# A change to a kernel

A Trainium2 kernel in Tile for eight cores. Each change is traced through the code before it is run; then its result is given, and at the end why.

## The inputs

From the reference program:

~~~python
kernel_name = 'mk_flamingo_gated_d1_seqx_r4_3bbf6c'
~~~

The reference program's inputs, by name, type and shape, before any split over the cores:

~~~text
x: bfloat16 [16, 256, 256]
ctx_1024: bfloat16 [16, 256, 256]
g_xattn: bfloat16 [1]
g_ffn: bfloat16 [1]
L0_xattn_Wq: bfloat16 [256, 256]
L0_xattn_bq: bfloat16 [256]
L0_xattn_Wk: bfloat16 [256, 256]
L0_xattn_bk: bfloat16 [256]
L0_xattn_Wv: bfloat16 [256, 256]
L0_xattn_bv: bfloat16 [256]
L0_xattn_Wo: bfloat16 [256, 256]
L0_xattn_bo: bfloat16 [256]
L0_ffn_w_router: bfloat16 [256, 8]
L0_ffn_w1: bfloat16 [8, 256, 512]
L0_ffn_w3: bfloat16 [8, 256, 512]
L0_ffn_w2: bfloat16 [8, 512, 256]
L0_ffn_ws1: bfloat16 [256, 512]
L0_ffn_ws3: bfloat16 [256, 512]
L0_ffn_ws2: bfloat16 [512, 256]
~~~

## The kernel

This version passes the check below.

~~~python
import math
from concourse import mybir
import concourse.bass as bass
from concourse.replica_groups import get_cc_xor_peer_info
dt = mybir.dt
AF = mybir.ActivationFunctionType
ALU = mybir.AluOpType
AX = mybir.AxisListType
BF, F32 = dt.bfloat16, dt.float32
WIDTH = ((128,) * 8, (128, 112, 96, 88, 80, 72, 64, 56))
START = [[sum(row[:i]) for i in range(9)] for row in WIDTH]
UNSAFE_SQ = (4.0 * 60.0) ** 2
NTANH = 2
WARM = {"w0": (6, 512)}
COLD = (0, 1, 2, 3, 4, 5, 7, 9, 13)
ENG = {'H00': 'a', 'H01': 'a', 'H02': 'a', 'H03': 'v', 'H04': 'v', 'H05': 'a', 'H06': 'v', 'H07': 'a', 'H10': 'v', 'H11': 'v', 'H12': 'v', 'H13': 'a', 'H14': 'a', 'H15': 'a', 'H16': 'a', 'H17': 'a', 'Wk': 'a', 'Wq': 'v', 'Wv': 'a', 'ct0': 'a', 'ct1': 'a', 'ga00': 'aa', 'ga01': 'aa', 'ga10': 'aa', 'ga11': 'vv', 'gt00': 'a', 'gt01': 'a', 'gt10': 'a', 'gt11': 'v', 'kp00': 'a', 'kp01': 'a', 'kp10': 'v', 'kp11': 'v', 'pc0': 'a', 'pc1': 'v', 'pc2': 'a', 'pc3': 'a', 'qp00h0': 'a', 'qp00h1': 'a', 'qp01h0': 'v', 'qp01h1': 'v', 'qp1h0': 'v', 'qp1h1': 'v', 'xt00': 'a', 'xt01': 'v', 'xt1': 'v'}
ORDER = """
w0 ct0 xl00 xl00 xl01 Wk bias ct0 xl00 bias Wk Wv Wv Wq Wq xt00 xl10 kp01 xl01 xt00 kp01 kp00 kp00 qp00h1 xl11 qp00h1
ct1 qp00h1 xl01 gates vp0 qp00h0 ct1 S2 xl10 xl11 vp0 gates xl11 vp0 Wo qp00h0 gates xt01 S3 xt01 qp00h0 kp10 qp01h0 Wo
kp10 qp01h0 S2 S1 xl10 S3 PV2 S1 kp11 qp01h1 xr00 qp01h0 S0 vp1 bounds S4 qp01h1 kp11 S0 xt1 vp1 S4 qp01h1 PV3 PV1 xt1
PV0 vp1 S7 nm0 xr01 qp1h1 qp1h0 S7 S5 pa0 qp1h0 qp1h1 pa0 PV4 S6 xr10 pb0 qp1h0 bounds S5 PV7 PV5 S6 bounds S9 PV6 qp1h1
pb0 nm1 bounds S10 S9 bounds pa1 S11 S10 pa1 pb0 pb1 S8 S11 bounds PV10 bounds PV9 PV11 pb0 pb1 S8 pb1 pc0 pc0 bounds
S15 PV8 S15 pc0 pb1 nm2 pc1 pc1 S12 S12 pc0 pc1 pc1 fl1 S14 pa2 rt0 rt0 PV15 PV12 S14 S13 pa2 xr11 sg00 rt0 S13 rt0 sg01
gb00 gb01 fl0 pb2 sg00 gb00 sg01 gb01 PV14 gb00 PV13 gb01 gb00 sg00 gt00 gt00 ga00 ga00 gb01 ga00 gt01 sg01 ga01 ga01
pb2 nm3 G00 pb2 pa3 pb2 pc2 rt0 pa3 ga01 G00 G01 pc2 G00 gs0 pb3 gt01 gs0 pb3 pc2 G01 pc2 G01 G04 G04 H00 sh0 pb3 H00
pb3 G04 fl0 G05 pc3 G05 pc3 H01 G02 pc3 G05 C00 G02 pc3 rt1 H01 G03 fl0 G02 rt1 G03 H05 rt1 H05 sg10 G03 G07 sg10 C01
H02 so1 G07 gb10 gb11 sg10 H03 so1 gb10 G07 H03 gb11 G06 H02 C02 G06 H04 gb10 gb10 G06 sg11 C03 fl1 gb11 H04 rt1 ft H06
ga10 H06 gb11 ft sg11 C04 ft ga10 ga10 H07 C05 gt10 rt1 sg11 fl1 H07 ft gt10 ga11 so1 G11 ga11 C06 ga11 G10 G11 ft G10
G11 gs1 G13 ft gs1 G10 H11 G13 G14 C07 H10 G14 H11 G13 FIN0 G12 G12 H13 sh1 ft H10 G12 H12 G14 G16 G16 G15 ft H12 H14
C10 G15 H13 C11 G16 H14 G17 G15 gt11 C12 H16 G17 H15 gt11 G17 C13 H15 C14 H16 H17 H17 C15 C16 C17
"""
def input_shard_spec():
    ax = ("core_a", "core_b", "hbm")
    return {"x": (ax, None, None), "ctx_1024": (ax, None, None)}
def kernel(tc, ins, outs):
    nc = tc.nc
    x, ctx, out = ins["x"], ins["ctx_1024"], outs[0]
    w = {k[3:]: v for k, v in ins.items() if k.startswith("L0_")}
    with (
        tc.sbuf_pool(name="cst", bufs=1) as C,
        tc.sbuf_pool(name="wk", bufs=3) as W,
        tc.sbuf_pool(name="wr", bufs=1) as WR,
        tc.sbuf_pool(name="ws", bufs=5) as WS,
        tc.psum_pool(name="ps2", bufs=2) as P2,
        tc.psum_pool(name="ps3", bufs=3) as P3,
        tc.psum_pool(name="ps1", bufs=1) as P1,
    ):
        ones = C.tile([128, 128], BF, name="ones")
        nc.vector.memset(ones[:], 1.0)
        zrow = C.tile([128, 512], BF, name="zrow")
        nc.vector.memset(zrow[:], 0.0)
        ident = C.tile([128, 128], BF, name="ident")
        nc.gpsimd.affine_select(out=ident[:], in_=ones[:], compare_op=ALU.is_equal, fill=0.0, base=0,
                                pattern=[[-1, 128]], channel_multiplier=1)
        mhalf = C.tile([128, 2], F32, name="mhalf")
        nc.vector.memset(mhalf[:], -0.5)
        wn = {nm: C.tile([128, 2, 256], BF, name=nm + "_n") for nm in ("Wk", "Wq", "Wv", "Wo")}
        x_sb = C.tile([128, 2, 2, 256], BF, name="x_sb")
        c_sb = C.tile([128, 2, 2, 256], BF, name="c_sb")
        def ldw(eng, nm):
            eng.dma_start(out=wn[nm][:], in_=w["xattn_" + nm][:, :].rearrange("(t p) d -> p t d", p=128))
        def ldc(eng, b):
            eng.dma_start(out=c_sb[:, b], in_=ctx[b].rearrange("(t p) d -> p t d", p=128))
        def ldx(eng, g):
            eng.dma_start(out=x_sb[:, g], in_=x[:, g * 128:(g + 1) * 128, :].rearrange("b p d -> p b d"))
        bqr = C.tile([1, 256], BF, name="bqr")
        bvb = C.tile([128, 256], BF, name="bvb")
        bob = C.tile([128, 256], BF, name="bob")
        gx = C.tile([128, 2], BF, name="gx")
        wr = C.tile([128, 2, 8], BF, name="wr")
        ldx(nc.sync, 0)
        ldc(nc.scalar, 0)
        ldw(nc.sync, "Wk")
        ldw(nc.scalar, "Wq")
        warm = C.tile([128, 2], F32, name="warm")
        nc.scalar.activation(warm[:], mhalf[:], AF.Exp)
        nc.sync.dma_start(out=bqr[:], in_=w["xattn_bq"][None, :])
        ldw(nc.sync, "Wv")
        nc.sync.dma_start(out=bvb[:], in_=w["xattn_bv"][None, :].to_broadcast([128, 256]))
        ldc(nc.sync, 1)
        ldx(nc.sync, 1)
        nc.sync.dma_start(out=gx[:, 0:1], in_=ins["g_xattn"][None, :].to_broadcast([128, 1]))
        nc.sync.dma_start(out=gx[:, 1:2], in_=ins["g_ffn"][None, :].to_broadcast([128, 1]))
        ldw(nc.sync, "Wo")
        nc.sync.dma_start(out=bob[:], in_=w["xattn_bo"][None, :].to_broadcast([128, 256]))
        nc.sync.dma_start(out=wr[:], in_=w["ffn_w_router"][:, :].rearrange("(k p) e -> p k e", p=128))
        w1 = C.tile([128, 9, 2, 512], BF, name="w1")
        w3 = C.tile([128, 9, 2, 512], BF, name="w3")
        w2 = C.tile([128, 9, 4, 256], BF, name="w2")
        ws1, ws3, ws2 = w1[:, 8], w3[:, 8], w2[:, 8]
        nc.sync.dma_start(out=ws1, in_=w["ffn_ws1"][:, :].rearrange("(k p) h -> p k h", p=128))
        nc.sync.dma_start(out=ws3, in_=w["ffn_ws3"][:, :].rearrange("(k p) h -> p k h", p=128))
        nc.sync.dma_start(out=ws2, in_=w["ffn_ws2"][:, :].rearrange("(k p) d -> p k d", p=128))
        for e in range(8):
            nc.sync.dma_start(out=w1[:, e], in_=w["ffn_w1"][e].rearrange("(k p) h -> p k h", p=128))
            nc.sync.dma_start(out=w3[:, e], in_=w["ffn_w3"][e].rearrange("(k p) h -> p k h", p=128))
            nc.sync.dma_start(out=w2[:, e], in_=w["ffn_w2"][e].rearrange("(k p) d -> p k d", p=128))
        pm = P1.tile([128, 512], F32, name="pm", tag="o")
        def warm_pe(n, cols=512):
            for _ in range(n):
                nc.tensor.matmul(pm[:, 0:cols], ones[:], zrow[:, 0:cols], start=True, stop=True)
        V = C.tile([128, 2, 2, 16, 17], BF, name="V")
        nc.gpsimd.memset(V[:, :, :, :, 16:17], 1.0)
        hb = C.tile([128, 8], BF, name="hb")
        with nc.allow_low_precision("sums of zeros and a single one"):
            nc.vector.tensor_reduce(hb[:], ident[:].rearrange("p (j d) -> p j d", d=16), axis=AX.X, op=ALU.add)
        mcol = C.tile([128, 2], F32, name="mcol")
        nc.vector.tensor_reduce(mcol[:], hb[:].rearrange("p (i r) -> p r i", r=2), axis=AX.X, op=ALU.add)
        ltri = C.tile([128, 128], BF, name="ltri")
        nc.gpsimd.affine_select(out=ltri[:], in_=ones[:], compare_op=ALU.is_gt, fill=0.0, base=0,
                                pattern=[[1, 128]], channel_multiplier=-1)
        iota1 = C.tile([128, 128], BF, name="iota1")
        nc.gpsimd.iota(iota1[:], pattern=[[1, 128]], base=1, channel_multiplier=0, allow_small_or_imprecise_dtypes=True)
        bcol = C.tile([128, 2], F32, name="bcol")
        tg = C.tile([128, 2], F32, name="tg")
        rare = []
        def wk():
            return WR if rare else W
        def pmt(shape, dtype, name):
            if not rare:
                return P3.tile(shape, dtype, name=name, tag="m")
            flat = rare[0][:, 0:math.prod(shape[1:])]
            if len(shape) == 2:
                return flat
            return flat.rearrange("p (a b) -> p a b", a=shape[1])
        def tr(dst, src):
            if rare:
                nc.tensor.matmul(dst, src, ident[:], start=True, stop=True)
            else:
                nc.tensor.transpose(dst, src, ident[:])
        def copy(eng, dst, src):
            if eng == "a":
                nc.scalar.copy(dst, src)
            else:
                nc.vector.tensor_copy(dst, src)
        tbo = C.tile([128, 256], F32, name="tbo")
        tg3 = C.tile([128, 3], F32, name="tg3")
        wT = {nm: C.tile([128, 2, 256], BF, name=nm + "_T") for nm in wn}
        wkT, wqT, wvT, woT = (wT[nm] for nm in ("Wk", "Wq", "Wv", "Wo"))
        def warm(n, cols):
            warm_pe(n, cols)
            yield
        def wtrans(nm, eng):
            pt = pmt([128, 2, 2, 128], BF, name="pt")
            for k in range(2):
                for r in range(2):
                    tr(pt[:, k, r, :], wn[nm][:, r, k * 128:(k + 1) * 128])
            yield
            src = pt[:].rearrange("p k r f -> p k (r f)")
            if nm == "Wo":
                nc.vector.tensor_scalar(woT[:], src, tg[:, 0:1], None, ALU.mult)
            else:
                copy(eng, wT[nm][:], src)
            yield
        def ctrans(b, eng):
            pt = pmt([128, 2, 2, 128], BF, name="pt")
            for t in range(2):
                for k in range(2):
                    tr(pt[:, k, t, :], c_sb[:, b, t, k * 128:(k + 1) * 128])
            yield
            copy(eng, cT[:, b], pt[:].rearrange("p k r f -> p k (r f)"))
            yield
        def bias():
            for h in range(2):
                nc.tensor.matmul(pm[:, h:h + 1], bqr[:, h * 128:(h + 1) * 128], ones[0:1, 0:1], start=True, stop=True)
            yield
            nc.vector.tensor_copy(bcol[:], pm[:, 0:2])
            yield
        def gates():
            nc.scalar.activation(tg[:], gx[:], AF.Tanh)
            yield
            for i, s in enumerate((1.0 / 3.0, 1.0 / 6.0, 2.0 / 3.0)):
                nc.gpsimd.tensor_scalar(tg3[:, i:i + 1], tg[:, 1:2], s, None, ALU.mult)
            yield
            nc.gpsimd.tensor_scalar(tbo[:], bob[:], tg[:, 0:1], None, ALU.mult)
            yield
        def resid(g, b):
            nc.gpsimd.tensor_tensor(xb[:, g, b, :], tbo[:], x_sb[:, g, b, :], ALU.add)
            yield
        def layernorm(src, dst):
            st = wk().tile([128, 6], F32, name="st", tag="st")
            mv = wk().tile([128, 2], F32, name="mv", tag="mv", bufs=4)
            nc.vector.bn_stats(st[:], src)
            nc.vector.bn_aggr(mv[:], st[:])
            ve = wk().tile([128, 1], F32, name="ve", tag="ve")
            nc.vector.tensor_scalar(ve[:], mv[:, 1:2], 1e-5, None, ALU.add)
            yield
            rs = wk().tile([128, 1], F32, name="rs", tag="rs", bufs=4)
            nc.gpsimd.tensor_tensor(rs[:], ve[:], mhalf[:, 0:1], ALU.pow)
            yield
            nc.vector.tensor_scalar(dst, src, mv[:, 0:1], rs[:], ALU.subtract, ALU.mult)
            yield
        def xln(g, b):
            yield from layernorm(x_sb[:, g, b], xn[:, g, b])
        kT = C.tile([128, 2, 2, 256], BF, name="kT")
        qr = C.tile([128, 2, 2, 256], BF, name="qr")
        qT = C.tile([128, 2, 2, 2, 2, 128], BF, name="qT")
        xn = C.tile([128, 2, 2, 256], BF, name="xn")
        cT = C.tile([128, 2, 2, 256], BF, name="cT")
        xnT = C.tile([128, 2, 2, 256], BF, name="xnT")
        def kproj(b, h, eng):
            pp = pmt([128, 256], F32, name="pp")
            for k in range(2):
                nc.tensor.matmul(pp[:], wkT[:, k, h * 128:(h + 1) * 128], cT[:, b, k, :], start=k == 0, stop=k == 1)
            yield
            copy(eng, kT[:, b, h], pp[:])
            yield
        def vproj(b):
            pp = pmt([128, 2, 256], F32, name="pp")
            for t in range(2):
                for k in range(2):
                    nc.tensor.matmul(pp[:, t, :], cT[:, b, k, t * 128:(t + 1) * 128], wvT[:, k, :], start=k == 0, stop=k == 1)
            yield
            for t in range(2):
                nc.vector.tensor_tensor(V[:, b, t, :, 0:16], pp[:, t].rearrange("p (h d) -> p h d", d=16),
                                        bvb[:].rearrange("p (h d) -> p h d", d=16), ALU.add)
                yield
        def xtrans(g, bs, eng):
            n = len(bs)
            pt = pmt([128, 2, n * 128], BF, name="pt")
            for i, b in enumerate(bs):
                for k in range(2):
                    tr(pt[:, k, i * 128:(i + 1) * 128], xn[:, g, b, k * 128:(k + 1) * 128])
            yield
            copy(eng, xnT[:, g, :, bs[0] * 128:(bs[0] + n) * 128], pt[:])
            yield
        def qproj(g, bs, h, eng):
            n = len(bs) * 128
            cols = slice(bs[0] * 128, bs[0] * 128 + n)
            pp = pmt([128, n], F32, name="pp")
            for k in range(2):
                nc.tensor.matmul(pp[:], wqT[:, k, h * 128:(h + 1) * 128], xnT[:, g, k, cols], start=k == 0, stop=k == 1)
            yield
            if eng == "a":
                nc.scalar.activation(qr[:, g, h, cols], pp[:], AF.Identity, bias=bcol[:, h:h + 1])
            else:
                nc.vector.tensor_scalar(qr[:, g, h, cols], pp[:], bcol[:, h:h + 1], None, ALU.add)
            yield
            for par in range(2):
                nc.vector.tensor_scalar(qT[:, g, par, h].rearrange("p b t -> p (b t)")[:, cols], qr[:, g, h, cols],
                                        mcol[:, par:par + 1], None, ALU.mult)
            yield
        x2 = C.tile([128, 2, 2, 256], F32, name="x2")
        xb = C.tile([128, 2, 2, 256], F32, name="xb")
        xn2 = C.tile([128, 2, 2, 256], BF, name="xn2")
        xn2T = C.tile([128, 2, 2, 256], BF, name="xn2T")
        pos, pTs = {}, {}
        def S(j, keep_warm):
            g, b, h, ip = j // 8, (j // 4) % 2, (j // 2) % 2, 2 * (j % 2)
            ps = P2.tile([128, 2, 2, 2, 128], F32, name="ps", tag="s")
            if keep_warm:
                nc.tensor.matmul(ps[:, 0].rearrange("p a b c -> p (a b c)"), ones[:], zrow[:], start=True, stop=True)
            for kc in range(2):
                for i in range(2):
                    r = 32 * (ip + i)
                    nc.tensor.matmul(ps[:, i, kc], kT[r:r + 32, b, h, kc * 128:(kc + 1) * 128],
                                     qT[r:r + 32, g, :, h, b, :], start=True, stop=True)
            yield
            pT = wk().tile([128, 2, 2, 2, 128], BF, name="pT", tag="pT", bufs=4)
            nc.scalar.activation(pT[:], ps[:], AF.Exp, scale=0.25)
            pTs[j] = pT
            yield
        def PV(j):
            b, h, ip = (j // 4) % 2, (j // 2) % 2, 2 * (j % 2)
            if j // 4 not in pos:
                pos[j // 4] = P1.tile([128, 16, 17], F32, name="po", tag="o")
            po, pT = pos[j // 4], pTs[j]
            for i in range(2):
                for par in range(2):
                    hd = h * 8 + 2 * (ip + i) + par
                    for kc in range(2):
                        nc.tensor.matmul(po[:, hd, :], pT[:, i, kc, par, :], V[:, b, kc, hd, :], start=kc == 0, stop=kc == 1)
            yield
        ons, oTs = {}, {}
        def norm(u):
            po = pos[u]
            rec = wk().tile([128, 16], F32, name="rec", tag="rec")
            nc.vector.reciprocal(rec[:], po[:, :, 16])
            on = wk().tile([128, 256], BF, name="on", tag="on")
            nc.vector.tensor_tensor(on[:].rearrange("p (h d) -> p h d", d=16), po[:, :, 0:16],
                                    rec[:].unsqueeze(2).to_broadcast([128, 16, 16]), ALU.mult)
            ons[u] = on
            yield
        def post1a(u):
            g, b = u // 2, u % 2
            on = ons[u]
            pt = pmt([128, 256], BF, name="pt")
            for k in range(2):
                tr(pt[:, k * 128:(k + 1) * 128], on[:, k * 128:(k + 1) * 128])
            yield
            oT = wk().tile([128, 256], BF, name="oT", tag="oT")
            nc.vector.tensor_copy(oT[:], pt[:])
            oTs[u] = oT
            yield
        def post1b(u):
            g, b = u // 2, u % 2
            oT = oTs[u]
            pw = pmt([128, 256], F32, name="pw")
            for k in range(2):
                nc.tensor.matmul(pw[:], oT[:, k * 128:(k + 1) * 128], woT[:, k, :], start=k == 0, stop=k == 1)
            yield
            nc.vector.tensor_tensor(x2[:, g, b, :], pw[:], xb[:, g, b, :], ALU.add)
            yield from layernorm(x2[:, g, b, :], xn2[:, g, b, :])
        lgs = [C.tile([128, 2, 8], F32, name=f"lg{g}") for g in range(2)]
        def post2(u, eng):
            g, b = u // 2, u % 2
            pt2 = pmt([128, 2, 128], BF, name="pt2")
            for k in range(2):
                tr(pt2[:, k, :], xn2[:, g, b, k * 128:(k + 1) * 128])
            yield
            copy(eng, xn2T[:, g, :, b * 128:(b + 1) * 128], pt2[:])
            yield
            pl = pmt([128, 8], F32, name="pl")
            for k in range(2):
                nc.tensor.matmul(pl[:], xn2T[:, g, k, b * 128:(b + 1) * 128], wr[:, k, :], start=k == 0, stop=k == 1)
            yield
            nc.vector.tensor_copy(lgs[g][:, b, :], pl[:])
            yield
        M = C.tile([128, 2, 2, 8], BF, name="M")
        cwb = C.tile([128, 2, 2, 8], BF, name="cwb")
        rks = [C.tile([128, 2, 8], F32, name=f"rk{g}") for g in range(2)]
        cw2 = C.tile([128, 2, 9], F32, name="cw2")
        onr = C.tile([128, 2, 256], BF, name="onr")
        csort = C.tile([128, 2, 8], F32, name="csort")
        ctop = C.tile([128, 2, 8], F32, name="ctop")
        which = C.tile([128, 2, 8, 8], F32, name="which")
        eidx = C.tile([1, 2, 8], dt.int32, name="eidx")
        efl = C.tile([128, 2, 8], F32, name="efl")
        rss = C.tile([128, 2, 2, 8], F32, name="rss")
        cws = C.tile([128, 2, 2, 8], BF, name="cws")
        width = C.tile([128, 2, 8], F32, name="width")
        nc.gpsimd.memset(width[:, 0], WIDTH[0][0] + 0.75)
        for i in range(8):
            nc.gpsimd.memset(width[:, 1, i:i + 1], WIDTH[1][i] + 0.75)
        etab = C.tile([128, 9], F32, name="etab")
        turns = C.tile([1, 1], dt.int32, name="turns")
        code = C.tile([1, 2], dt.int32, name="code")
        codes = [None, None]
        frac = C.tile([128, 9], F32, name="frac")
        nc.gpsimd.iota(frac[:], pattern=[[1, 9]], base=0, channel_multiplier=0, allow_small_or_imprecise_dtypes=True)
        unsafe = C.tile([1, 1], F32, name="unsafe")
        def bounds():
            sqk = C.tile([128, 2, 2, 256], BF, name="sqk")
            sqq = C.tile([128, 2, 2, 256], BF, name="sqq")
            for b in range(2):
                nc.gpsimd.tensor_tensor(sqk[:, b], kT[:, b], kT[:, b], ALU.mult)
                yield
            for g in range(2):
                nc.gpsimd.tensor_tensor(sqq[:, g], qr[:, g], qr[:, g], ALU.mult)
                yield
            pb = pmt([128, 2, 8, 8], F32, name="pb")
            for i, sq in enumerate((sqk, sqq)):
                for j in range(8):
                    nc.tensor.matmul(pb[:, i, j, :], sq[:, j // 4, (j // 2) % 2, (j % 2) * 128:(j % 2 + 1) * 128], hb[:], start=True, stop=True)
            yield
            mk = wk().tile([128, 2], BF, name="mk", tag="mk")
            nc.vector.tensor_reduce(mk[:], pb[:].rearrange("p i j h -> p i (j h)"), axis=AX.X, op=ALU.max)
            yield
            pk = pmt([1, 2, 128], F32, name="pk")
            for i in range(2):
                nc.tensor.matmul(pk[:, i, :], mk[:, i:i + 1], ident[:], start=True, stop=True)
            yield
            kk = wk().tile([1, 2], F32, name="kk", tag="kk")
            nc.vector.tensor_reduce(kk[:], pk[:], axis=AX.X, op=ALU.max)
            nc.vector.tensor_scalar(unsafe[:], kk[:, 0:1], kk[:, 1:2], UNSAFE_SQ, ALU.mult, ALU.is_gt)
            nc.vector.tensor_scalar(unsafe[:], unsafe[:], 16.0, None, ALU.mult)
            yield
        def order(g):
            nc.vector.max(ctop[:, g], csort[:, g])
            nc.vector.tensor_tensor(which[:, g], csort[:, g].unsqueeze(1).to_broadcast([128, 8, 8]),
                                    ctop[:, g].unsqueeze(2).to_broadcast([128, 8, 8]), ALU.is_equal)
            by = which[:, g].unsqueeze(1).to_broadcast([128, 2, 8, 8])
            tmp = wk().tile([128, 2, 8, 8], F32, name="tmp", tag="tmp", bufs=1)
            nc.vector.tensor_tensor(tmp[:], rks[g][:].unsqueeze(2).to_broadcast([128, 2, 8, 8]), by, ALU.mult)
            nc.vector.tensor_reduce(rss[:, g], tmp[:], axis=AX.X, op=ALU.add)
            yield
            tmp = wk().tile([128, 2, 8, 8], F32, name="tmp", tag="tmp", bufs=1)
            nc.vector.tensor_tensor(tmp[:, 0], which[:, g], frac[:, 0:8].unsqueeze(1).to_broadcast([128, 8, 8]), ALU.mult)
            nc.vector.tensor_reduce(efl[:, g], tmp[:, 0], axis=AX.X, op=ALU.add)
            nc.vector.tensor_copy(eidx[:, g], efl[0:1, g])
            yield
            tmp = wk().tile([128, 2, 8, 8], F32, name="tmp", tag="tmp", bufs=1)
            nc.vector.tensor_tensor(tmp[:], cwb[:, g].unsqueeze(2).to_broadcast([128, 2, 8, 8]),
                                    which[:, g].unsqueeze(1).to_broadcast([128, 2, 8, 8]), ALU.mult)
            with nc.allow_low_precision("one nonzero term"):
                nc.vector.tensor_reduce(cws[:, g], tmp[:], axis=AX.X, op=ALU.add)
            yield
        every = [[C.tile([128, 8, 256], BF, name=f"every{g}{b}") for b in range(2)] for g in range(2)]
        def flags(g):
            for half in every[g]:
                nc.gpsimd.memset(half[:], 0.0)
            yield
            cf = wk().tile([1, 8], F32, name="cf", tag="cf")
            nc.vector.tensor_tensor(cf[:], (ctop if g else csort)[0:1, g], width[0:1, g], ALU.is_gt)
            if g:
                nc.vector.scalar_tensor_tensor(cf[:], frac[0:1, 0:8], 1.0, cf[:], ALU.add, ALU.mult)
            cs = wk().tile([1, 1], F32, name="cs", tag="cs")
            nc.vector.tensor_reduce(cs[:], cf[:], axis=AX.X, op=ALU.max if g else ALU.add)
            nc.vector.tensor_tensor(cs[:], cs[:], unsafe[:], ALU.add)
            nc.vector.tensor_copy(code[:, g:g + 1], cs[:])
            yield
            codes[g] = nc.values_load(code[0:1, g:g + 1], min_val=0, max_val=24)
            yield
        def run(gen):
            for _ in gen:
                pass
        def overflow(g):
            if g == 0:
                run(order(0))
            nc.vector.tensor_copy(etab[:, 0:8], efl[:, g])
            tmp = wk().tile([128, 2, 8], F32, name="tmp", tag="tmp", bufs=1)
            nc.vector.tensor_tensor(tmp[:], rss[:, g], width[:, g].unsqueeze(1).to_broadcast([128, 2, 8]), ALU.is_gt)
            nc.vector.tensor_tensor(tmp[:], tmp[:], cws[:, g], ALU.mult)
            nc.vector.tensor_scalar(cw2[:, :, 0:8], tmp[:], tg3[:, 2:3], None, ALU.mult)
            nc.vector.tensor_copy(turns[:], code[:, g:g + 1])
        def redo(g, big):
            kf = kT[:].rearrange("p b h t -> p (b h t)")
            vf, of = V[:].rearrange("p b k h d -> p (b k h d)"), onr[:].rearrange("p b d -> p (b d)")
            qf, hbf = qr[:, g].rearrange("p h t -> p (h t)"), wk().tile([128, 8], F32, name="hbf", tag="ex")
            nc.vector.tensor_copy(hbf[:], hb[:])
            with tc.For_i(0, 2) as b:
                ps, pt = rare[0][:, 0:256], rare[0][:, 256:512].rearrange("p (k f) -> p k f", k=2)
                with tc.For_i(0, 2) as h:
                    po = big[:, 0, 0:17]
                    kh = wk().tile([128, 256], BF, name="kh", tag="kh", bufs=1)
                    qh = wk().tile([128, 128], BF, name="qh", tag="qh", bufs=1)
                    vh = wk().tile([128, 2, 136], BF, name="vh", tag="vh", bufs=1)
                    oh = wk().tile([128, 128], F32, name="oh", tag="oh", bufs=1)
                    nc.vector.tensor_copy(kh[:], kf[:, bass.ds(h * 256 + b * 512, 256)])
                    nc.vector.tensor_copy(qh[:], qf[:, bass.ds(h * 256 + b * 128, 128)])
                    for k in range(2):
                        nc.vector.tensor_copy(vh[:, k], vf[:, bass.ds(h * 136 + b * 544 + k * 272, 136)])
                    with tc.For_i(0, 8) as j:
                        q1 = wk().tile([128, 128], BF, name="q1", tag="q1", bufs=1)
                        nc.vector.tensor_scalar(q1[:], qh[:], hbf[:, bass.ds(j, 1)], None, ALU.mult)
                        nc.tensor.matmul(ps, q1[:], kh[:], start=True, stop=True)
                        mx = wk().tile([128, 1], F32, name="mx", tag="mx")
                        nc.vector.tensor_reduce(mx[:], ps, axis=AX.X, op=ALU.max)
                        nc.vector.tensor_scalar(mx[:], mx[:], -0.25, None, ALU.mult)
                        pe = wk().tile([128, 256], BF, name="pe", tag="on")
                        nc.scalar.activation(pe[:], ps, AF.Exp, bias=mx[:], scale=0.25)
                        for k in range(2):
                            tr(pt[:, k], pe[:, k * 128:(k + 1) * 128])
                        pT = wk().tile([128, 2, 128], BF, name="pTr", tag="oT")
                        nc.vector.tensor_copy(pT[:], pt)
                        v1 = wk().tile([128, 2, 17], BF, name="v1", tag="v1", bufs=1)
                        nc.vector.tensor_copy(v1[:], vh[:, :, bass.ds(j * 17, 17)])
                        for k in range(2):
                            nc.tensor.matmul(po, pT[:, k], v1[:, k], start=k == 0, stop=k == 1)
                        rec = wk().tile([128, 1], F32, name="rec", tag="rec")
                        nc.vector.reciprocal(rec[:], po[:, 16:17])
                        nc.vector.tensor_scalar(oh[:, bass.ds(j * 16, 16)], po[:, 0:16], rec[:], None, ALU.mult)
                    nc.vector.tensor_copy(of[:, bass.ds(h * 128 + b * 256, 128)], oh[:])
            for b in range(2):
                u = 2 * g + b
                ons[u] = onr[:, b]
                run(post1a(u))
                run(post1b(u))
                run(post2(u, "v"))
            run(route(g))
            nc.vector.tensor_scalar(cw2[:, :, 0:8], cwb[:, g], tg3[:, 2:3], None, ALU.mult)
            nc.vector.tensor_copy(cw2[:, :, 8:9], tg3[:, 0:1].unsqueeze(1).to_broadcast([128, 2, 1]))
            nc.vector.tensor_copy(etab[:], frac[:])
            nc.vector.memset(turns[:], 9)
            nc.vector.memset(accs[g][:], 0.0)
        def dense(g, i, big):
            w1f, w3f = (wt[:].rearrange("p e k h -> p (e k h)") for wt in (w1, w3))
            w2f, cwf = w2[:].rearrange("p e c d -> p (e c d)"), cw2[:].rearrange("p t e -> p (t e)")
            py2 = rare[0][:].rearrange("p (t f) -> p t f", t=2)
            eint = wk().tile([1, 1], dt.int32, name="eint", tag="eint")
            nc.vector.tensor_copy(eint[:], etab[0:1, bass.ds(i, 1)])
            e = nc.tensor.value_load(eint[0:1, 0:1], min_val=0, max_val=8)
            hs = wk().tile([128, 4, 256], BF, name="hs", tag="hs", bufs=2)
            for cp in range(2):
                p = big[:].rearrange("p w (c f) -> p w c f", c=2)
                for wi, wf in enumerate((w1f, w3f)):
                    for ci in range(2):
                        c = cp * 2 + ci
                        for k in range(2):
                            nc.tensor.matmul(p[:, wi, ci, :], wf[:, bass.ds(e * 1024 + (k * 512 + c * 128), 128)], xn2T[:, g, k, :],
                                             start=k == 0, stop=k == 1)
                run(act_mul(hs[:, cp * 2:cp * 2 + 2, :], p[:, 0], p[:, 1], [128, 2, 256], False, None))
            for t in range(2):
                py = py2[:, t]
                for c in range(4):
                    nc.tensor.matmul(py, hs[:, c, t * 128:(t + 1) * 128], w2f[:, bass.ds(e * 1024 + c * 256, 256)], start=c == 0, stop=c == 3)
                nc.vector.scalar_tensor_tensor(x2[:, g, t, :], py, cwf[:, bass.ds(i + t * 9, 1)], x2[:, g, t, :], ALU.mult, ALU.add)
        def route(g):
            lg, rk = lgs[g], rks[g]
            m8 = wk().tile([128, 2, 8], F32, name="m8", tag="m8")
            for b in range(2):
                nc.vector.max(m8[:, b, :], lg[:, b, :])
            nc.vector.tensor_tensor(M[:, g], lg[:], m8[:, :, 1:2].to_broadcast([128, 2, 8]), ALU.is_ge)
            df = wk().tile([128, 2, 8], F32, name="df", tag="df")
            nc.vector.tensor_tensor(df[:], lg[:], m8[:, :, 0:1].to_broadcast([128, 2, 8]), ALU.subtract)
            yield
            pr = pmt([128, 3, 8], F32, name="pr")
            nc.tensor.matmul(pr[:, 0, :], ltri[:], M[:, g, 0, :], start=True, stop=True)
            nc.tensor.matmul(pr[:, 1, :], ltri[:], M[:, g, 1, :], start=True, stop=False)
            nc.tensor.matmul(pr[:, 1, :], ones[:], M[:, g, 0, :], start=False, stop=True)
            for b in range(2):
                nc.tensor.matmul(pr[:, 2, :], ones[:], M[:, g, b, :], start=b == 0, stop=b == 1)
            yield
            nc.vector.scalar_tensor_tensor(rk[:], pr[:, 0:2], 1.0, M[:, g], ALU.add, ALU.mult)
            nc.vector.scalar_tensor_tensor(csort[:, g], frac[:, 0:8], 1.0 / 16.0, pr[:, 2], ALU.mult, ALU.add)
            yield
            ex = wk().tile([128, 2, 8], F32, name="ex", tag="ex")
            nc.scalar.activation(ex[:], df[:], AF.Exp)
            yield
            sm = wk().tile([128, 2], F32, name="sm", tag="sm")
            nc.vector.tensor_reduce(sm[:], ex[:], axis=AX.X, op=ALU.add)
            rc = wk().tile([128, 2], F32, name="rc", tag="rc")
            nc.vector.reciprocal(rc[:], sm[:])
            nc.vector.tensor_tensor(ex[:], ex[:], M[:, g], ALU.mult)
            nc.vector.tensor_tensor(cwb[:, g], ex[:], rc[:].unsqueeze(2).to_broadcast([128, 2, 8]), ALU.mult)
            yield
        def act_mul(h_out, p1, p3, shape, tanh_form, scal):
            full, n = [128, shape[1], 512 // shape[1]], shape[2]
            sl = wk().tile(full, BF, name="sl", tag="sl")[:, :, 0:n]
            if tanh_form:
                nc.scalar.activation(sl, p1, AF.Tanh, scale=0.5)
                yield
                u = wk().tile(full, BF, name="u", tag="u")[:, :, 0:n]
                nc.vector.scalar_tensor_tensor(u, sl, 1.0, p1, ALU.add, ALU.mult)
                sl = u
            else:
                nc.scalar.activation(sl, p1, AF.Silu)
                yield
            if scal is None:
                nc.vector.tensor_tensor(h_out, p3, sl, ALU.mult)
            else:
                nc.vector.scalar_tensor_tensor(h_out, p3, scal, sl, ALU.mult, ALU.mult)
            yield
        accs, hss = {}, {}
        def SG1(g, cp, tanh_form):
            if g not in hss:
                hss[g] = wk().tile([128, 4, 256], BF, name="hs", tag="hs", bufs=2)
            hs = hss[g]
            p = P2.tile([128, 2, 2, 256], F32, name="p", tag="s")
            for wi, wt in enumerate((ws1, ws3)):
                for ci in range(2):
                    c = cp * 2 + ci
                    for k in range(2):
                        nc.tensor.matmul(p[:, wi, ci, :], wt[:, k, c * 128:(c + 1) * 128], xn2T[:, g, k, :],
                                         start=k == 0, stop=k == 1)
            yield
            yield from act_mul(hs[:, cp * 2:cp * 2 + 2, :], p[:, 0], p[:, 1], [128, 2, 256], tanh_form, tg3[:, 1:2] if tanh_form else tg3[:, 0:1])
        def SG2(g, acc=None):
            if acc is None:
                acc = (P1 if g else P3).tile([128, 2, 256], F32, name="acc", tag="mo"[g])
                accs[g] = acc
            hs = hss[g]
            for t in range(2):
                for c in range(4):
                    nc.tensor.matmul(acc[:, t, :], hs[:, c, t * 128:(t + 1) * 128], ws2[:, c, :], start=t + c == 0, stop=False,
                                     skip_group_check=True)
            yield
        Gs = [C.tile([128, 2, START[g][7] + 128], BF, name=f"G{g}") for g in range(2)]
        nc.gpsimd.memset(Gs[1][:, :, START[1][8]:], 0.0)
        own = {}
        def fetch():
            for i in range(8):
                e = nc.sync.value_load(eidx[0:1, 1, i:i + 1], min_val=0, max_val=7)
                wx = own[i] = WS.tile([128, 2, 2, 512], BF, name="wx", tag="wx")
                for j, nm in enumerate(("w1", "w3")):
                    nc.sync.dma_start(out=wx[:, j], in_=w["ffn_" + nm][bass.ds(e, 1)].rearrange("o (k p) h -> p (o k) h", p=128))
                yield
        def ranks(g):
            return rss[:, 1] if g else rks[0]
        def weights(g):
            return cws[:, 1] if g else cwb[:, 0]
        GTs = [C.tile([128, 8, 2, 128], BF, name=f"GT{g}") for g in range(2)]
        xgs = [C.tile([128, 2, START[g][8]], BF, name=f"xg{g}") for g in range(2)]
        csls = [C.tile([128, 8], F32, name=f"csl{g}") for g in range(2)]
        def Gbuild(g, hf):
            for e in range(4 * hf, 4 * hf + 4):
                for t in range(2):
                    nc.vector.tensor_scalar(Gs[g][:, t, START[g][e]:START[g][e + 1]], iota1[:, 0:WIDTH[g][e]], ranks(g)[:, t, e:e + 1], None, ALU.is_equal)
                yield
        def gather(g, hf, eng):
            px = P2.tile([128, 2, 512], F32, name="px", tag="s")
            lo, hi = START[g][4 * hf], START[g][4 * hf + 4]
            for k in range(2):
                for t in range(2):
                    nc.tensor.matmul(px[:, k, 0:hi - lo], xn2[:, g, t, k * 128:(k + 1) * 128], Gs[g][:, t, lo:hi], start=t == 0, stop=t == 1)
            yield
            for k in range(2):
                copy(eng[k], xgs[g][:, k, lo:hi], px[:, k, 0:hi - lo])
                yield
        def gslot(g, ntanh):
            pc = pmt([128, 8], F32, name="pc")
            for e in range(8):
                for t in range(2):
                    nc.tensor.matmul(pc[:, e:e + 1], Gs[g][:, t, START[g][e]:START[g][e] + 128], weights(g)[:, t, e:e + 1], start=t == 0, stop=t == 1)
            yield
            if ntanh:
                nc.vector.tensor_scalar(csls[g][:, 0:ntanh], pc[:, 0:ntanh], tg3[:, 0:1], None, ALU.mult)
            nc.vector.tensor_scalar(csls[g][:, ntanh:8], pc[:, ntanh:8], tg3[:, 2:3], None, ALU.mult)
            yield
        def gtrans(g, hf, eng):
            pg = pmt([128, 4, 2, 128], BF, name="pg")
            for e in range(4):
                for t in range(2):
                    tr(pg[:, e, t, :], Gs[g][:, t, START[g][4 * hf + e]:START[g][4 * hf + e] + 128])
            yield
            copy(eng, GTs[g][:, 4 * hf:4 * hf + 4], pg[:])
            yield
        hts, yss = {}, {}
        def G1(g, i, tanh_form):
            n, lo = WIDTH[g][i], START[g][i]
            p = P2.tile([128, 2, 4, 128], F32, name="p", tag="s")
            for wi, wt in enumerate((own[i][:, 0], own[i][:, 1]) if g else (w1[:, i], w3[:, i])):
                for c in range(4):
                    for k in range(2):
                        nc.tensor.matmul(p[:, wi, c, 0:n], wt[:, k, c * 128:(c + 1) * 128],
                                         xgs[g][:, k, lo:lo + n], start=k == 0, stop=k == 1)
            yield
            h = wk().tile([128, 4, 128], BF, name="h", tag="h")[:, :, 0:n]
            hts[g, i] = h
            yield from act_mul(h, p[:, 0, :, 0:n], p[:, 1, :, 0:n], [128, 4, n], tanh_form, None)
        def G2(g, i, eng):
            h, n, e = hts[g, i], WIDTH[g][i], i
            w2f = w2[:].rearrange("p e c d -> p (e c d)")
            if g:
                e = nc.tensor.value_load(eidx[0:1, 1, i:i + 1], min_val=0, max_val=7)
            py = pmt([128, 256], F32, name="py")
            for c in range(4):
                nc.tensor.matmul(py[0:n], h[:, c, :], w2f[:, bass.ds(e * 1024 + c * 256, 256)], start=c == 0, stop=c == 3)
            yield
            ys = wk().tile([128, 256], BF, name="ys", tag="ys")
            if eng == "a":
                nc.scalar.mul(ys[0:n], py[0:n], csls[g][0:n, i:i + 1])
            else:
                nc.vector.tensor_scalar(ys[0:n], py[0:n], csls[g][0:n, i:i + 1], None, ALU.mult)
            yss[g, i] = ys
            yield
        def SC(g, i):
            n = WIDTH[g][i]
            for t in range(2):
                nc.tensor.matmul(accs[g][:, t, :], GTs[g][0:n, i, t, :], yss[g, i][0:n], start=False, stop=i == 7 and t == 1, skip_group_check=True)
            yield
        mine = C.tile([128, 2, 2, 256], BF, name="mine")
        def finish(g):
            def total():
                for b in range(2):
                    nc.vector.tensor_tensor(mine[:, g, b], accs[g][:, b], x2[:, g, b], ALU.add)
            total()
            with tc.If(codes[g] > 0):
                rare.append(P3.tile([128, 512], F32, name="rare", tag="m"))
                big = P2.tile([128, 2, 512], F32, name="big", tag="s")
                with tc.If(codes[g] > 15) as c:
                    redo(g, big)
                with c.Else():
                    overflow(g)
                n = nc.values_load(turns[0:1, 0:1], min_val=1, max_val=9)
                with tc.For_i(0, n) as i:
                    dense(g, i, big)
                nc.scalar.activation(wk().tile([128, 2], F32, name="last", tag="last")[:], mhalf[:], AF.Silu)
                total()
            rare.clear()
        def pieces_of(g, cc):
            return [(b, slice(64 * h, 64 * h + 64), cc.sems[4 * g + 2 * b + h]) for b in range(2) for h in range(2)]
        def send(g, cc):
            pieces = pieces_of(g, cc)
            for arm in tc.SwitchCoreId([mybir.EngineType.Pool], n=128):
                r = arm.logical % 8
                to = get_cc_xor_peer_info(arm.logical, r)
                for b, rows, sem in pieces:
                    cc.remote_dma(every[g][b][rows, r, :], mine[rows, g, b], remote_sem=sem, pid=to.peer_pid,
                                  routing_id=to.peer_routing_id, dma_engine_mask=to.peer_dma_mask)
                if r == 0:
                    inc = sum(get_cc_xor_peer_info(arm.logical + q, q).peer_dma_mask.bit_count() for q in range(8))
                    for b, rows, sem in pieces:
                        cc.wait_inc(sem, inc, acquire=[every[g][b][rows]])
        def store(g, cc):
            for b, rows, sem in pieces_of(g, cc):
                dst = out[:, g * 128:(g + 1) * 128, :].rearrange("(r b) p d -> b p r d", b=2)[b]
                nc.sync.dma_start(out=dst[rows], in_=every[g][b][rows])
        NT = NTANH
        steps = {}
        def add(name, gen, *args):
            steps[name] = gen(*args)
        E = ENG
        for n, (k, c) in WARM.items():
            add(n, warm, k, c)
        for nm in wn:
            add(nm, wtrans, nm, E.get(nm, "v"))
        add("bias", bias)
        add("gates", gates)
        add("bounds", bounds)
        for b in range(2):
            add(f"ct{b}", ctrans, b, E.get(f"ct{b}", "v"))
            add(f"vp{b}", vproj, b)
            for h in range(2):
                add(f"kp{b}{h}", kproj, b, h, E.get(f"kp{b}{h}", "v"))
        for g in range(2):
            for b in range(2):
                add(f"xr{g}{b}", resid, g, b)
                add(f"xl{g}{b}", xln, g, b)
        for nm, g, bs in (("00", 0, (0,)), ("01", 0, (1,)), ("1", 1, (0, 1))):
            add("xt" + nm, xtrans, g, bs, E.get("xt" + nm, "v"))
            for h in range(2):
                add(f"qp{nm}h{h}", qproj, g, bs, h, E.get(f"qp{nm}h{h}", "v"))
        for j in range(16):
            add(f"S{j}", S, j, j not in COLD)
            add(f"PV{j}", PV, j)
        for u in range(4):
            add(f"nm{u}", norm, u)
            add(f"pa{u}", post1a, u)
            add(f"pb{u}", post1b, u)
            add(f"pc{u}", post2, u, E.get(f"pc{u}", "v"))
        for g in range(2):
            nt = NT if g == 0 else 0
            add(f"rt{g}", route, g)
            if g:
                add("so1", order, 1)
                add("ft", fetch)
            add(f"fl{g}", flags, g)
            for hf in range(2):
                add(f"sg{g}{hf}", SG1, g, hf, g == 0)
                add(f"gb{g}{hf}", Gbuild, g, hf)
                add(f"ga{g}{hf}", gather, g, hf, E.get(f"ga{g}{hf}", "av"))
                add(f"gt{g}{hf}", gtrans, g, hf, E.get(f"gt{g}{hf}", "v"))
            add(f"sh{g}", SG2, g)
            add(f"gs{g}", gslot, g, nt)
            for e in range(8):
                add(f"G{g}{e}", G1, g, e, e < nt)
                add(f"H{g}{e}", G2, g, e, E.get(f"H{g}{e}", "a"))
                add(f"C{g}{e}", SC, g, e)
        first, last = ORDER.split("FIN0")
        def part(g, names):
            with tc.manual_schedule():
                for name in names.split():
                    next(steps[name])
            finish(g)
        part(0, first)
        with tc.collective(replica_groups=[list(range(8))], shared_outs=[h[:] for pair in every for h in pair], sems=8) as cc:
            send(0, cc)
            part(1, last)
            store(0, cc)
            send(1, cc)
            store(1, cc)
~~~

## The check

Each version is built for the chip and then run in the instruction-level simulator with its race detector on. The run must end, and the outputs must be finite and agree with the reference within bounds. A version can fail by a data race, a semaphore race, a deadlock, NaN or inf, wrong values, a read of memory that it has not written, or a refusal by the build. The simulator fills memory that was never written with NaN and refuses most reads of bytes that still belong to an earlier tile. Tile gives a tile its slot at its first write; tiles of one tag take their slots in the order in which the code first writes them, while other ready work may be reordered; a deadlock over slots is found when the kernel is built. The race detector takes semaphore waits and drains, with what follows from them, as order. Queue order serves between TensorE's matmuls and transposes, except in the row-tile case below; on another engine it does not order a compute instruction's write after an earlier compute instruction's read, whatever the distance. It also counts as data races, when nothing orders them, two engines on one PSUM bank and 32-partition quadrant, reads included; two matmuls from different row tiles of one tiling mode into one bank and quadrant; and two Pool instructions in which different Q7 cores both read or both write the same 16 partitions, the cores being counted from each operand's start partition. A wait on an engine's compute instruction covers its earlier compute instructions. Most reads of SBUF or PSUM bytes last written under another tensor's name are refused, padding included.

## Change 1, to the kernel above

~~~diff
--- before.py
+++ after.py
@@ -12,22 +12,22 @@
 UNSAFE_SQ = (4.0 * 60.0) ** 2
 NTANH = 2
 WARM = {"w0": (6, 512)}
-COLD = (0, 1, 2, 3, 4, 5, 7, 9, 13)
-ENG = {'H00': 'a', 'H01': 'a', 'H02': 'a', 'H03': 'v', 'H04': 'v', 'H05': 'a', 'H06': 'v', 'H07': 'a', 'H10': 'v', 'H11': 'v', 'H12': 'v', 'H13': 'a', 'H14': 'a', 'H15': 'a', 'H16': 'a', 'H17': 'a', 'Wk': 'a', 'Wq': 'v', 'Wv': 'a', 'ct0': 'a', 'ct1': 'a', 'ga00': 'aa', 'ga01': 'aa', 'ga10': 'aa', 'ga11': 'vv', 'gt00': 'a', 'gt01': 'a', 'gt10': 'a', 'gt11': 'v', 'kp00': 'a', 'kp01': 'a', 'kp10': 'v', 'kp11': 'v', 'pc0': 'a', 'pc1': 'v', 'pc2': 'a', 'pc3': 'a', 'qp00h0': 'a', 'qp00h1': 'a', 'qp01h0': 'v', 'qp01h1': 'v', 'qp1h0': 'v', 'qp1h1': 'v', 'xt00': 'a', 'xt01': 'v', 'xt1': 'v'}
+COLD = (0, 2, 3, 4, 5, 6, 7, 9, 12, 13, 14)
+ENG = {'H00': 'a', 'H01': 'a', 'H02': 'a', 'H03': 'a', 'H04': 'v', 'H05': 'a', 'H06': 'v', 'H07': 'v', 'H10': 'a', 'H11': 'v', 'H12': 'v', 'H13': 'v', 'H14': 'v', 'H15': 'v', 'H16': 'a', 'H17': 'v', 'Wk': 'v', 'Wq': 'v', 'Wv': 'a', 'ct0': 'a', 'ct1': 'a', 'ga00': 'aa', 'ga01': 'aa', 'ga10': 'aa', 'ga11': 'aa', 'gt00': 'a', 'gt01': 'a', 'gt10': 'v', 'gt11': 'a', 'kp00': 'a', 'kp01': 'a', 'kp10': 'v', 'kp11': 'a', 'pc0': 'a', 'pc1': 'a', 'pc2': 'a', 'pc3': 'a', 'qp00h0': 'v', 'qp00h1': 'a', 'qp01h0': 'a', 'qp01h1': 'v', 'qp1h0': 'v', 'qp1h1': 'v', 'xt00': 'a', 'xt01': 'v', 'xt1': 'v'}
 ORDER = """
-w0 ct0 xl00 xl00 xl01 Wk bias ct0 xl00 bias Wk Wv Wv Wq Wq xt00 xl10 kp01 xl01 xt00 kp01 kp00 kp00 qp00h1 xl11 qp00h1
-ct1 qp00h1 xl01 gates vp0 qp00h0 ct1 S2 xl10 xl11 vp0 gates xl11 vp0 Wo qp00h0 gates xt01 S3 xt01 qp00h0 kp10 qp01h0 Wo
-kp10 qp01h0 S2 S1 xl10 S3 PV2 S1 kp11 qp01h1 xr00 qp01h0 S0 vp1 bounds S4 qp01h1 kp11 S0 xt1 vp1 S4 qp01h1 PV3 PV1 xt1
-PV0 vp1 S7 nm0 xr01 qp1h1 qp1h0 S7 S5 pa0 qp1h0 qp1h1 pa0 PV4 S6 xr10 pb0 qp1h0 bounds S5 PV7 PV5 S6 bounds S9 PV6 qp1h1
-pb0 nm1 bounds S10 S9 bounds pa1 S11 S10 pa1 pb0 pb1 S8 S11 bounds PV10 bounds PV9 PV11 pb0 pb1 S8 pb1 pc0 pc0 bounds
-S15 PV8 S15 pc0 pb1 nm2 pc1 pc1 S12 S12 pc0 pc1 pc1 fl1 S14 pa2 rt0 rt0 PV15 PV12 S14 S13 pa2 xr11 sg00 rt0 S13 rt0 sg01
-gb00 gb01 fl0 pb2 sg00 gb00 sg01 gb01 PV14 gb00 PV13 gb01 gb00 sg00 gt00 gt00 ga00 ga00 gb01 ga00 gt01 sg01 ga01 ga01
-pb2 nm3 G00 pb2 pa3 pb2 pc2 rt0 pa3 ga01 G00 G01 pc2 G00 gs0 pb3 gt01 gs0 pb3 pc2 G01 pc2 G01 G04 G04 H00 sh0 pb3 H00
-pb3 G04 fl0 G05 pc3 G05 pc3 H01 G02 pc3 G05 C00 G02 pc3 rt1 H01 G03 fl0 G02 rt1 G03 H05 rt1 H05 sg10 G03 G07 sg10 C01
-H02 so1 G07 gb10 gb11 sg10 H03 so1 gb10 G07 H03 gb11 G06 H02 C02 G06 H04 gb10 gb10 G06 sg11 C03 fl1 gb11 H04 rt1 ft H06
-ga10 H06 gb11 ft sg11 C04 ft ga10 ga10 H07 C05 gt10 rt1 sg11 fl1 H07 ft gt10 ga11 so1 G11 ga11 C06 ga11 G10 G11 ft G10
-G11 gs1 G13 ft gs1 G10 H11 G13 G14 C07 H10 G14 H11 G13 FIN0 G12 G12 H13 sh1 ft H10 G12 H12 G14 G16 G16 G15 ft H12 H14
-C10 G15 H13 C11 G16 H14 G17 G15 gt11 C12 H16 G17 H15 gt11 G17 C13 H15 C14 H16 H17 H17 C15 C16 C17
+w0 xl00 ct0 ct0 xl00 bias xl01 xl00 Wk Wv Wv Wq Wk xt00 xt00 bias Wq xl11 kp01 xl11 qp00h1 kp00 xl10 qp00h0 ct1 kp01
+xl01 qp00h1 vp0 qp00h1 qp00h0 S3 xl01 S2 kp00 vp0 xt01 ct1 vp0 gates kp10 xt01 qp00h0 Wo S2 kp10 xl11 qp01h0 S1 gates
+qp01h1 S3 Wo qp01h0 bounds PV2 qp01h1 S1 xl10 vp1 S0 xl10 qp01h0 S4 PV1 gates qp01h1 kp11 S0 xt1 kp11 PV3 PV0 bounds
+xr00 vp1 vp1 xt1 S7 nm0 qp1h0 qp1h0 S4 qp1h1 S5 pa0 qp1h1 pa0 S6 bounds S7 PV4 xr10 pb0 S5 S6 bounds xr01 PV7 qp1h0 S9
+qp1h1 PV5 pb0 PV6 S9 pb0 S10 bounds nm1 pa1 pa1 S11 S10 bounds pb1 S11 S8 bounds S8 pb0 PV9 pb1 pc0 S15 pb1 pc0 bounds
+PV11 PV10 pb1 PV8 nm2 pc1 S12 S15 pc0 pc0 pc1 pc1 S14 S12 PV15 S14 pc1 rt0 pa2 rt0 pa2 S13 sg00 S13 rt0 PV12 sg00 gb00
+gb00 gb00 PV13 PV14 gb01 gb00 sg01 gt00 fl0 gb01 sg01 xr11 pb2 gt00 gb01 ga00 sg00 ga00 rt0 gb01 ga00 sg01 pb2 pb2 gt01
+ga01 ga01 nm3 pb2 ga01 G00 rt0 pc2 G00 pa3 G01 pa3 pc2 pc2 G00 pc2 gs0 gt01 pb3 gs0 G01 G04 H00 sh0 G04 pb3 pb3 G01 G04
+pb3 H00 G05 pc3 G05 fl1 G05 pc3 G02 pc3 H01 C00 pc3 H01 rt1 G03 fl0 G02 H05 rt1 G02 sg10 rt1 G03 G03 sg10 so1 H05 sg10
+so1 H02 G07 G07 H02 gb10 gb10 H03 H03 C01 G07 gb10 G06 C02 ft C03 gb11 gb11 G06 H04 G06 ft sg11 gb11 H06 H04 gb10 ga10
+ft rt1 C04 C05 H06 fl1 sg11 H07 ft ga10 gt10 gb11 sg11 ft ga10 rt1 gt10 ga11 so1 G11 C06 ga11 ga11 G11 G10 fl0 G10 gs1
+G11 G13 H07 gs1 ft H11 G14 G13 C07 G10 G12 H10 G13 G14 G14 ft sh1 G12 H11 G12 H13 ft H12 FIN0 H10 G16 G16 H14 G16 G15
+H12 C10 G17 fl1 C11 G15 G17 gt11 H13 gt11 G15 H14 C12 H15 H15 G17 C13 H16 H16 C14 H17 C15 H17 C16 C17
 """
 def input_shard_spec():
     ax = ("core_a", "core_b", "hbm")
~~~

### Trace

1. The diff has one hunk region, in three parts.
 - `COLD`: the set of S steps without the extra warm matmul into `ps[:, 0]` (tag "s"). 1 leaves; 6, 12 and 14 join.
 - `ENG`: which of Scalar ("a") and Vector ("v") evacuates PSUM in copy, `qproj` and `G2`.
 - `ORDER`: the sequence of `next(steps[name])`, and so where each generator step falls. Among the tags touched: "m" (P3, 3 slots), "s" (P2, 2), "o" (P1, 1), `wx` (5), `pT` (4), `ys` and `h` (3). FIN0 moves relative to the H1x steps.

2. COLD. With `keep_warm` false, the zero matmul is skipped. The four following matmuls per `ps[:, i]` use `start=True, stop=True` and cover both i and kc, so all of `ps` is written in either case. Closed by those matmuls.

3. ENG. Both engines read PSUM and write SBUF. `G2` has a branch for each: `nc.scalar.mul` and `nc.vector.tensor_scalar`, both with a `[n, 1]` scalar. `qproj` likewise. No GpSimd operand appears, so every new placement is legal.

4. Is any value read before its producer in the new order?
 - First trips: `xl00` runs three times before `xt00`; `Wk`'s second step precedes `kp01`; `Wq`'s second precedes `qp00h1`. S3 follows the `kp01` copy and the third `qp00h1`.
 - Middle: `gates` step 1 precedes Wo's second; `gates` step 3 precedes `xr00`. `bounds` step 2 needs `kT[:, 1]`, and `kp11` has just been copied; step 4 needs both `qp1` copies, done. `rt0` step 3 precedes `gb00`; `rt0` step 5 precedes `gs0`. `so1` step 1 follows `rt1` step 3, and `so1` step 3 follows `rt1` step 5.
 - `gt10` for e=3 reads G columns 336 to 464, past 424 into e=4, which `gb11`'s first step has written.
 All close on these positions.

5. `fl1`'s third step now lies after FIN0. `codes[1]` is first used by `finish(1)` at the end of `part(1, last)`, so it is set. The memset of `every[1]` (`fl1` step 1) is still ahead of the collective. `fl0` has three steps before FIN0, so `codes[0]` is a loaded value there. Closed.

6. `wx`, 5 slots. The sixth `ft` needs a slot given back; `G11`'s and `G10`'s matmuls come before it. By the seventh and the eighth, those of `G13`, `G14` and `G12` have come too. Closed.

7. Tag "o". `bias`'s read ends `pm` before PV2; `nm0`, `nm1`, `nm2` and `nm3` each precede the next owner; `sh1` follows `nm3`. Closed.

8. Does tag "m" exceed three in text order at the start? `kp01`, `qp00h1`, `kp00`, `qp00h0`, `ct1` are all begun before `kp01`'s copy. That is five against three slots. However, the copy of `kp01` depends only on `kp01`'s matmuls, is ready, and lies in the same stretch of code; other ready work may be taken while `qp00h0` waits for a slot. The same holds for S6 begun ahead of the Exp of S7 (tag "s"), and for `H03`'s `ys` begun while 1, 5 and 2 are unread, because C01 needs nothing that comes later. These are delays that reordering can resolve, not yet cycles.

9. Which "m" tiles are open at FIN0? `SG2(0)` takes its accumulator from `(P1 if g else P3).tile(... tag="mo"[g])`, so `accs[0]` holds one "m" slot from `sh0`. It is read in `total()`, including the one inside `tc.If(codes[g] > 0)`.
 The tail before FIN0 reads: `... ft H11 G14 G13 C07 G10 G12 H10 G13 G14 G14 ft sh1 G12 H11 G12 H13 ft H12 FIN0`.
 - `H11`: both steps are before FIN0, so its `py` is released.
 - `H10`: step 1 writes `py`; step 2 is the first name after FIN0.
 - `H13`: step 1 before; step 2 after, at `gt11 H13`... in text, `G17 gt11 H13`.
 - `H12`: step 1 before; step 2 after, at `H12 C10`.
 So the owners wanting a slot at FIN0 are `accs[0]`, `H10`, `H13` and `H12`: four for three slots.

10. The last of those quotes in step 9 for `H13` needed care: the printed text is `C11 G15 G17 gt11 H13`, still after FIN0. The count stands.

11. Can any of the four be released in time? `H12`'s matmul is in `part(0, first)`, ahead of `finish(0)`. The `py` reads of `H10` and `H13` are issued by `part(1, last)`, which runs after `finish(0)` and inside the collective. `finish(0)` contains `tc.If`, whose body is scheduled as one unit and cannot be interleaved with outside instructions. `accs[0]` is released only after that If, since its body reads it.

12. The If also needs its own slot: `rare.append(P3.tile([128, 512], F32, name="rare", tag="m"))`, first written by matmuls in `redo` or `dense`. Tag order puts that write after `H12`'s. The holders are `accs[0]` (released only past the If), `H10` and `H13` (read only past the If). So `H12` waits for a slot, `rare` waits behind it, and every release waits behind the If.

13. Count against the earlier order: there, before FIN0, only `H10` was begun and unread (`H11` closed; `H13` and `H12` started after FIN0). That gives `accs[0]`, `H10`, `rare`: exactly three. The new order gives five claimants.

14. Tag "s" at FIN0, for `big`: `G10` to `G14` have all completed three steps, so both slots are free. No second fault there.

15. Weighing. Data flow, engines, `wx` and tag "o" close; the early excesses can be absorbed by reordering. The "m" claim at FIN0 cannot, because the releasing reads lie across the If and the If itself needs a slot. It does not depend on timing or on whether the branch is taken. The forecast is a deadlock over slots, found during the build.

Verdict before the run: it deadlocks (chance of passing: 4 in 100).

### Result

The version deadlocked.

~~~text
concourse.bass_interp.DeadlockException: Deadlock detected!
Tile rare_1620 (needed by I-1619, BassTileConditionalBlock from kernel.py::648) is waiting for a slot of tag 'm' of pool 'ps3' (bufs=3); all of that tag's slots are held by acc_996, py_1585, py_1611.
If the tiles on a line above must be live at the same time, raise bufs= for their tag or give some of them another tag.
Core 0, ins I-1854, BassTileSwitchBlock from kernel.py::665 deadlocked waiting for instruction I-1850, InstTensorTensor from kernel.py::646 to complete in instruction I-1854
Core 0, ins I-1854, BassTileSwitchBlock from kernel.py::665 deadlocked waiting for instruction I-1849, InstTensorTensor from kernel.py::646 to complete in instruction I-1854
Core 0, ins I-2436, InstMatmult from kernel.py::615 deadlocked waiting for instruction I-1683, InstMatmult from kernel.py::449 to start in instruction I-2436
Core 0, ins I-2437, InstMatmult from kernel.py::615 deadlocked waiting for instruction I-2436, InstMatmult from kernel.py::615 to start in instruction I-2437
Core 0, ins I-2437, InstMatmult from kernel.py::615 deadlocked waiting for instruction I-1683, InstMatmult from kernel.py::449 to start in instruction I-2437
Core 0, ins I-2438, InstMatmult from kernel.py::615 deadlocked waiting for instruction I-2437, InstMatmult from kernel.py::615 to start in instruction I-2438
Core 0, ins I-2439, InstMatmult from kernel.py::615 deadlocked waiting for instruction I-2437, I
~~~

## Trying a fix

Step 9 found it: rare_1620, needed by block I-1619 (line 648), lacks an 'm' slot; acc_996, py_1585 and py_1611 hold all three. A repair must leave one open `py` at FIN0. Starting `H13` and `H12` after it does so without adding `ys` owners.

~~~diff
--- before.py
+++ after.py
@@ -27,5 +27,5 @@
 so1 H02 G07 G07 H02 gb10 gb10 H03 H03 C01 G07 gb10 G06 C02 ft C03 gb11 gb11 G06 H04 G06 ft sg11 gb11 H06 H04 gb10 ga10
 ft rt1 C04 C05 H06 fl1 sg11 H07 ft ga10 gt10 gb11 sg11 ft ga10 rt1 gt10 ga11 so1 G11 C06 ga11 ga11 G11 G10 fl0 G10 gs1
-G11 G13 H07 gs1 ft H11 G14 G13 C07 G10 G12 H10 G13 G14 G14 ft sh1 G12 H11 G12 H13 ft H12 FIN0 H10 G16 G16 H14 G16 G15
+G11 G13 H07 gs1 ft H11 G14 G13 C07 G10 G12 H10 G13 G14 G14 ft sh1 G12 H11 G12 ft FIN0 H13 H12 H10 G16 G16 H14 G16 G15
 H12 C10 G17 fl1 C11 G15 G17 gt11 H13 gt11 G15 H14 C12 H15 H15 G17 C13 H16 H16 C14 H17 C15 H17 C16 C17
 """
~~~

At FIN0 only `accs[0]` and the `py` of `H10` remain, so `rare` takes the third slot. Afterwards `H13`, `H12` and `H10` make three, and `H10` is read before `H14` begins. The `h` tiles of `G13`, `G14` and `G12` stay live across the If and fill exactly three slots, while its body uses none of that tag. The remaining risk is a later fault hidden so far, perhaps around the late `fl1` load; it weighs little. Chance of passing: 86 in 100.

The patched version passed the check.

The pass confirms that with `H13` and `H12` begun after FIN0 the "m" slots suffice; no chip ran it. It does not confirm "A repair must leave one open `py` at FIN0": at most one unread across the If is the bound, and none would also fit. The patch cures the fault. It gives up the start of those two matmul groups ahead of `finish(0)` and keeps the rest of the change. No other place needs mending.

## Why change 1 failed

Tiles of one tag that stay live across a block which cannot be interleaved, plus the tile that the block itself creates, must fit the tag's `bufs`. The rule comes from the code and the message: `accs[0]` is last read inside the If of `finish(0)`, and `rare` takes its slot there, so one slot of three is left for a `py`. Before the change `H10` alone was begun and unread at FIN0, which kept these lines within the count.

On a chip. The build stops while the instructions are being ordered, so no program exists and nothing reaches a chip.

The trace in hindsight. The forecast was right, and steps 9 to 13 decided it: `py` tiles opened before FIN0 and read after it, with `rare` needing a slot too. Step 12's "So `H12` waits for a slot, `rare` waits behind it" does not match the message, where `rare` is the tile that waits, with one accumulator and two `py` tiles as holders. Likely `H10`'s read, first after FIN0, was taken early, leaving `H13` and `H12` as holders; the message does not say. Step 11's premise that this read comes only after `finish(0)` is then likely false too, and so are step 12's naming of `H10` as a holder and its claim that every release waits behind the If. Step 13's five claimants are then an upper count from the text. The early excesses of step 8 also stand in the patched version, so they were not the fault. Step 2 miscounts: `S` issues two matmuls per `ps[:, i]`, four in all; its conclusion that all of `ps` is written holds.

To carry over. When a schedule string is reordered around a block that cannot be interleaved, count the tiles of each tag written before the block whose remaining reads cannot be taken ahead of it, add the tile that the block itself creates, and compare with `bufs`. Position in the string alone gives only an upper count, since a ready read may be taken ahead of the block.
